# A change to a kernel

A Trainium2 kernel in Tile for eight cores. Each change is traced through the code before it is run; then its result is given, and at the end why.

## The inputs

From the reference program:

~~~python
kernel_name = 'mk_decoder_postln_d1_seqx_r4_7557f7'
~~~

The reference program's inputs, by name, type and shape, before any split over the cores:

~~~text
x: bfloat16 [16, 128, 1024]
ctx_4096: bfloat16 [16, 128, 1024]
L0_attn_w_q: bfloat16 [1024, 1024]
L0_attn_w_k: bfloat16 [1024, 1024]
L0_attn_w_v: bfloat16 [1024, 1024]
L0_attn_w_out: bfloat16 [1024, 1024]
L0_xattn_weight: bfloat16 [128, 128, 3]
L0_ffn_w_gate: bfloat16 [2752, 1024]
L0_ffn_w_up: bfloat16 [2752, 1024]
L0_ffn_w_down: bfloat16 [1024, 2752]
~~~

## The kernel

This version passes the check below.

~~~python
import numpy as np
import ml_dtypes
import concourse.bass as bass
import concourse.tile as tile
from concourse import mybir
BF = mybir.dt.bfloat16
F32 = mybir.dt.float32
ALU = mybir.AluOpType
ACT = mybir.ActivationFunctionType
AX = mybir.AxisListType
MAGIC = 12582912.0
SH8 = ("core_a", "core_b", "hbm")
NR = 8
I_DIM = 2752
IS = I_DIM // NR
NB = 22
def input_shard_spec():
    return {
        "x": (SH8, None, None),
        "ctx_4096": (SH8, None, None),
        "L0_attn_w_q": (SH8, None),
        "L0_attn_w_k": (SH8, None),
        "L0_attn_w_v": (SH8, None),
        "L0_attn_w_out": (SH8, None),
        "L0_ffn_w_gate": (SH8, None),
        "L0_ffn_w_up": (SH8, None),
        "L0_ffn_w_down": (SH8, None),
    }
def _consts():
    ident = np.eye(128, dtype=np.float32)
    perm = np.zeros((128, 128), np.float32)
    for h in range(2):
        for half in range(2):
            for f in range(32):
                perm[h * 64 + 2 * f + half, h * 64 + half * 32 + f] = 1.0
    inv = 1.0 / 10000.0 ** (np.arange(0, 64, 2, dtype=np.float32) / 64)
    ang = np.arange(128, dtype=np.float32)[:, None] * inv[None, :]
    c, s = np.cos(ang), np.sin(ang)
    mask = np.where(np.tril(np.ones((128, 128), bool)), 0.0, -1e9).astype(np.float32)
    blob = np.concatenate([ident, perm, c, c, -s, s, mask], axis=1)
    return blob.astype(ml_dtypes.bfloat16)
class Sched:
    def __init__(self):
        self.ops, self.idx, self.rings, self.pools = [], {}, {}, {}
    def op(self, name, engs, fn=None, deps=(), alloc=(), free=(), lat=0.0, bias=0.0):
        assert name not in self.idx, name
        self.idx[name] = len(self.ops)
        self.ops.append(dict(name=name, engs=engs, fn=fn, deps=list(deps), alloc=list(alloc), free=list(free), lat=lat, bias=bias))
        return name
    def run(self, xlat=0.13):
        ops, idx = self.ops, self.idx
        n = len(ops)
        deps = [[idx[d] for d in o["deps"]] for o in ops]
        succ = [[] for _ in range(n)]
        for i, ds in enumerate(deps):
            for d in ds:
                succ[d].append(i)
        prio = [None] * n
        def pr(i):
            if prio[i] is None:
                prio[i] = min(ops[i]["engs"].values()) + ops[i]["lat"] + ops[i]["bias"] + max([pr(j) + 0.1 for j in succ[i]], default=0.0)
            return prio[i]
        for i in range(n):
            pr(i)
        start, end, used = [None] * n, [None] * n, [None] * n
        slot = {}
        owner = {p: [None] * k for p, k in list(self.rings.items()) + list(self.pools.items())}
        cnt = {p: 0 for p in self.rings}
        fre = {}
        engs = sorted({e for o in ops for e in o["engs"]})
        eng_t = {e: 0.0 for e in engs}
        pend = set(range(n))
        freed_at = {}
        t = 0.0
        def can_alloc(o, t):
            c2, taken = dict(cnt), {}
            got = []
            for p, key in o["alloc"]:
                if p in self.rings:
                    sl = c2[p] % self.rings[p]
                    c2[p] += 1
                    if owner[p][sl] is not None and freed_at.get(owner[p][sl], 1e18) > t:
                        return None
                else:
                    sl = None
                    for q in range(self.pools[p]):
                        if (p, q) not in taken and (owner[p][q] is None or freed_at.get(owner[p][q], 1e18) <= t):
                            sl = q
                            break
                    if sl is None:
                        return None
                    taken[(p, sl)] = 1
                got.append((p, key, sl))
            return got, c2
        while pend:
            best = None
            nxt = 1e18
            for e in engs:
                if eng_t[e] > t + 1e-9:
                    nxt = min(nxt, eng_t[e])
            cands = []
            for i in pend:
                o = ops[i]
                if any(end[d] is None for d in deps[i]):
                    continue
                r = {}
                for e in o["engs"]:
                    rt = 0.0
                    for d in deps[i]:
                        l = ops[d]["lat"] + (0.0 if used[d] == e and e == "PE" else xlat)
                        rt = max(rt, end[d] + l)
                    r[e] = rt
                for e, rt in r.items():
                    if rt > t + 1e-9:
                        nxt = min(nxt, rt)
                    elif eng_t[e] <= t + 1e-9:
                        cands.append((-rt if e == "DMA" else prio[i], e, i))
            cands.sort(key=lambda c: (-c[0], c[2]))
            for _, e, i in cands:
                o = ops[i]
                if e not in o["engs"]:
                    continue
                if len(o["engs"]) > 1:
                    fin = {x: max(eng_t[x], t) + dd for x, dd in o["engs"].items()}
                    if fin[e] > min(fin.values()) + 1e-9:
                        continue
                g = can_alloc(o, t)
                if g is None:
                    continue
                best = (e, i, g)
                break
            if best is None:
                for v in freed_at.values():
                    if v > t + 1e-9:
                        nxt = min(nxt, v)
                if nxt > 1e17:
                    raise RuntimeError("stuck: " + str([ops[i]["name"] for i in pend][:20]))
                t = nxt
                continue
            e, i, (got, c2) = best
            cnt.update(c2)
            for p, key, sl in got:
                owner[p][sl] = key
                slot[key] = sl
                freed_at.pop(key, None)
            start[i], used[i] = t, e
            end[i] = t + ops[i]["engs"][e]
            eng_t[e] = end[i]
            for key in ops[i]["free"]:
                freed_at[key] = end[i] + xlat
            pend.discard(i)
        self.start, self.end, self.used, self.slot = start, end, used, slot
        order = sorted(range(n), key=lambda i: (start[i], i))
        return order
    def emit(self):
        for i in self.run():
            o = self.ops[i]
            if o["fn"] is not None:
                o["fn"](self.used[i])
def kernel(tc, ins, outs):
    nc = tc.nc
    G = [list(range(8))]
    out = outs[0]
    consts_d = nc.inline_tensor(_consts(), name="kconsts")
    with tc.tile_pool(name="main", bufs=1) as pool, \
         tc.psum_pool(name="pmm", bufs=4) as pmm, \
         tc.psum_pool(name="ptr", bufs=2) as ptr, \
         tc.psum_pool(name="psc", bufs=2) as psc:
        def T(off, shape, dt, name):
            return pool.tile(shape, dt, name=name, offset=off)
        class Bump:
            def __init__(self, start, end):
                self.p, self.end = start, end
            def __call__(self, shape, dt, name):
                n = int(np.prod(shape[1:])) * (2 if dt == BF else 4)
                n = (n + 31) // 32 * 32
                off = self.p
                self.p += n
                assert self.p <= self.end, (name, self.p, self.end)
                return T(off, shape, dt, name)
        O_A, O_WO, O_WG, O_WU, O_R, END = 0, 49152, 65536, 109568, 153600, 212992
        R = Bump(O_R, END)
        cst = R([128, 512], BF, "cst")
        ident, perm = cst[:, 0:128], cst[:, 128:256]
        cos64, sinns, maskc = cst[:, 256:320], cst[:, 320:384], cst[:, 384:512]
        wcT = R([128, 3, 128], BF, "wcT")
        onesf = R([128, 128], F32, "onesf")
        nhalf = R([128, 8], F32, "nhalf")
        magic = R([128, 8], F32, "magic")
        small = R([128, 64], F32, "small")
        st = [R([128, 80], F32, f"st{t}") for t in range(2)]
        p_xs = R.p
        xs = R([128, 2, 1024], BF, "xs")
        p_S = R.p
        S = R([128, 2, 3, 1024], BF, "S")
        p_gT = R.p
        gT = R([128, 8, IS], BF, "gT")
        uT = R([128, 8, IS], BF, "uT")
        dT = R([128, NB, 128], BF, "dT")
        R([128, 64], BF, "padT")
        p_x1 = R.p
        x1 = R([128, 2, 1026], BF, "x1")
        p_xT = R.p
        xT = [R([128, 8, 128], BF, f"xT{t}") for t in range(2)]
        p_qk = R.p
        qk = [[R([128, 1024], BF, f"qk{t}{i}") for i in range(2)] for t in range(2)]
        p_v = R.p
        v65 = [R([128, 16, 65], BF, f"v{t}") for t in range(2)]
        raw = [R([128, 512], BF, f"raw{i}") for i in range(2)]
        simt = [R([128, 24], F32, f"simt{b}") for b in range(2)]
        Wg = Bump(O_WG, O_WU)
        rq = Wg([128, 1024], BF, "rq")
        rk = Wg([128, 1024], BF, "rk")
        rv = Wg([128, 1024], BF, "rv")
        ro = Wg([128, 1024], BF, "ro")
        rg = Wg([128, 3, 1024], BF, "rg")
        oq = Wg([128, 8, 128], BF, "oq")
        ok = Wg([128, 8, 128], BF, "ok")
        ov = Wg([128, 8, 128], BF, "ov")
        oo = Wg([128, 8, 128], BF, "oo")
        scr = Wg([128, 2048], BF, "scr")
        U = Bump(O_WU, O_R)
        rd = U([128, I_DIM], BF, "rd")
        ru = U([128, 3, 1024], BF, "ru")
        rc = U([128, 384], BF, "rc")
        ar = [U([128, 512], BF, f"ar{i}") for i in range(2)]
        E = [U([128, 3, 8, 128], BF, f"E{b}") for b in range(2)]
        ctx = U([128, 2, 1024], BF, "ctx")
        e2 = [U([128, 1026], BF, f"e2_{b}") for b in range(2)]
        ee = [U([128, 1026], BF, f"ee_{b}") for b in range(2)]
        sq = [U([128, 40], F32, f"sq{b}") for b in range(2)]
        den = [U([128, 24], F32, f"den{b}") for b in range(2)]
        onesb = U([128, 2], BF, "onesb")
        sumsrc = U([16, 8], F32, "sumsrc")
        sumall = U([16, 8, 8], F32, "sumall")
        dummy = U([128, 8], F32, "dummy")
        wq = T(O_A, [128, 8, 1024], BF, "wq")
        wk = T(O_A + 16384, [128, 8, 1024], BF, "wk")
        wv = T(O_A + 32768, [128, 8, 1024], BF, "wv")
        wo = T(O_WO, [128, 8, 1024], BF, "wo")
        SYNC = mybir.DependencyInfo(mybir.DependencyClass.Sync, mybir.DependencyReason.DATA)
        def after(dma, ins):
            tc.add_manual_dep(dma.ins, ins.ins.name, SYNC, reason="load order")
        def cp(e, o, i):
            return (nc.vector.tensor_copy if e == "DVE" else nc.scalar.copy)(o, i)
        lz = {}
        def lazy(name, off, shape, dt):
            if name not in lz:
                lz[name] = T(off, shape, dt, name)
            return lz[name]
        def qkT(t, i):
            return lazy(f"qkT{t}{i}", O_A + t * 16384 + i * 2048, [128, 8, 128], BF)
        def Pb(t, g):
            return lazy(f"Pb{t}{g}", O_A + t * 16384 + 4096 + g * 2048, [128, 8, 128], BF)
        def PT(t, g):
            return lazy(f"PT{t}{g}", O_A + t * 16384 + 8192 + g * 2048, [128, 8, 128], BF)
        def ao(t):
            return lazy(f"ao{t}", O_A + t * 16384 + 12288, [128, 1024], BF)
        def aoT(t):
            return lazy(f"aoT{t}", O_A + t * 16384 + 14336, [128, 8, 128], BF)
        def Ft(t):
            return lazy(f"F{t}", O_A + 32768 + t * 6144, [128, 3, 1024], BF)
        def x2(t):
            return lazy(f"x2_{t}", (p_xT, p_qk)[t], [128, 1024], F32)
        def xqT(t):
            return lazy(f"xqT{t}", p_qk + 4096 + t * 2048, [128, 8, 128], BF)
        def zt(t):
            return lazy(f"z{t}", (O_A, p_v)[t], [128, 1024], F32)
        def xq(t):
            return lazy(f"xq{t}", (O_A + 4096, p_v + 4160)[t], [128, 1024], BF)
        def sg(t):
            return lazy(f"sg{t}", (p_gT, O_WO)[t], [128, I_DIM], BF)
        def hs(t):
            return lazy(f"hs{t}", p_S + t * 5504, [128, I_DIM], BF)
        def hqT(t):
            return lazy(f"hqT{t}", p_gT + 5504 + t * 5632, [128, NB, 128], BF)
        def hf(b):
            return lazy(f"hf{b}", O_WO + 5504 + b * 4096, [128, 1024], F32)
        def hqc(b):
            return lazy(f"hqc{b}", p_x1 + b * 2048, [128, 1024], BF)
        def y2(t):
            return lazy(f"y2_{t}", (p_v, O_WU)[t], [128, 1024], F32)
        def yo(t):
            return lazy(f"yo{t}", p_xs + t * 2048, [128, 1024], BF)
        wgl = lambda: lazy("wg", O_WG, [128, 8, 8, IS], BF)
        wul = lambda: lazy("wu", O_WU, [128, 8, 8, IS], BF)
        wdl = lambda: lazy("wd", O_A, [128, 8, NB, 128], BF)
        outv = out.rearrange("(r t) p e -> t p r e", t=2)
        PS = {}
        cc = {}
        hold = {}
        sn = sinns.rearrange("p (s f) -> p s f", s=2)
        scl, inv, scl127 = small[:, 16:19], small[:, 20:23], small[:, 28:31]
        rcv = rc[:].rearrange("o (c k) -> o k c", k=3)
        Z = Sched()
        Z.rings = dict(pmm=4, ptr=2, psc=2)
        Z.pools = dict(raw=2, hf=2, hqc=2)
        op = Z.op
        A1, D1 = "ACT", "DVE"
        EV = {"ACT": 0.9, "DVE": 0.6}
        EVS = {"ACT": 0.62, "DVE": 0.42}
        def send(c, i, dst, src, dview=None, sview=None):
            inc = c.remote_dma_broadcast_einops(dst[:] if dview is None else dview, src[:].rearrange("p a b -> p (a b)") if sview is None else sview, remote_sem=c.sems[i], repeat="R p f -> S p R f")
            c.wait_inc(c.sems[i], inc, acquire=[dst[:]])
        def tr8(key, src, idn):
            ps = ptr.tile([128, 8, 128], BF, name="tr")
            PS[key] = ps
            for k in range(8):
                nc.tensor.transpose(ps[:, k, :], src[:, k * 128:(k + 1) * 128], idn)
        def op_tr8(name, srcf, idn, dstf, deps, evdeps=(), engs=None, free=(), dur=0.53):
            op(name + ".t", {"PE": dur}, lambda e: tr8(name, srcf(), idn), deps, alloc=[("ptr", name)])
            op(name, engs or EV, lambda e: hold.__setitem__(name, cp(e, dstf(), PS[name][:])), [name + ".t", *evdeps], free=[name, *free])
        def slotN(w, n, k):
            return w[:].rearrange("p r (k o) -> p k r o", k=8)[:, k, n * 4:(n + 1) * 4, :]
        def proj(key, lhs, w, n, extra=None):
            ps = pmm.tile([128, 512], F32, name="mm")
            PS[key] = ps
            for k in range(8):
                nc.tensor.matmul(ps[:], lhs[:, k, :], slotN(w, n, k), start=(k == 0), stop=(k == 7 and extra is None))
            if extra is not None:
                nc.tensor.matmul(ps[:], ident, extra, start=False, stop=True)
        def gatedma(j, dmas, dep=None):
            gi = nc.gpsimd.memset(dummy[:, j:j + 1], 0.0)
            if dep is not None:
                after(gi, hold[dep])
            for i, (o, src) in enumerate(dmas):
                d_ = nc.sync.dma_start(out=o, in_=src)
                if i == 0:
                    after(d_, gi)
        op("L.rq", {"DMA": 0.76}, None, [], lat=1.4)
        op("L.cst", {"DMA": 0.4}, None, ["L.rq"], lat=1.4)
        op("L.xs", {"DMA": 1.6}, None, ["L.rq"], lat=1.4)
        op("L.rk", {"DMA": 0.8}, None, ["L.xs"], lat=1.4)
        op_tr8("tr_q", lambda: rq, perm, lambda: oq[:], ["L.rq", "L.cst"], engs={D1: 0.6}, dur=0.86)
        def snd(name, fn, deps, dur, region=()):
            op("T." + name, {"POOL": 0.3}, lambda e: fn(), [*deps, *region])
            op("S." + name, {"DMA": dur}, None, ["T." + name], lat=0.3)
        snd("q", lambda: send(cc["A"], 0, wq, oq), ["tr_q"], 5.83)
        op("G0", {"POOL": 0.1}, lambda e: gatedma(0, [(ctx[:], ins["ctx_4096"].rearrange("b s e -> s b e")), (rv[:], ins["L0_attn_w_v"][:, :])]), ["T.q"])
        op("L.ctx", {"DMA": 1.56}, None, ["G0"], lat=1.6)
        op("L.rv", {"DMA": 0.79}, None, ["L.ctx"], lat=1.6)
        for t in range(2):
            op_tr8(f"xT{t}", lambda t=t: xs[:, t], ident, lambda t=t: xT[t][:], ["L.xs", "L.cst"], dur=0.86)
        op_tr8("tr_k", lambda: rk, perm, lambda: ok[:], ["L.rk"], engs={D1: 0.6}, dur=0.86)
        snd("k", lambda: send(cc["A"], 1, wk, ok), ["tr_k", "L.rv"], 5.83)
        fl = []
        for (w, r) in (("L0_ffn_w_gate", rg), ("L0_ffn_w_up", ru)):
            fl.append((r[:, 0:2, :], ins[w][0:256, :].rearrange("(a p) e -> p a e", p=128)))
            fl.append((r[0:88, 2, :], ins[w][256:344, :]))
        fl += [(rd[:], ins["L0_ffn_w_down"][:, :]), (ro[:], ins["L0_attn_w_out"][:, :]), (rc[:], ins["L0_xattn_weight"].rearrange("o c k -> o (c k)"))]
        op("G1", {"POOL": 0.1}, lambda e: gatedma(1, fl), ["T.k"])
        op("L.rg", {"DMA": 2.1}, None, ["G1"], lat=1.6)
        op("L.ru", {"DMA": 2.1}, None, ["L.rg"], lat=1.6)
        op("L.rd", {"DMA": 2.1}, None, ["L.ru"], lat=1.6)
        op("L.ro", {"DMA": 0.8}, None, ["L.rd"], lat=1.6)
        op("L.rc", {"DMA": 0.3}, None, ["L.ro"], lat=1.6)
        op_tr8("tr_v", lambda: rv, ident, lambda: ov[:], ["L.rv"])
        def send_v():
            gi = nc.gpsimd.memset(dummy[:, 2:3], 0.0)
            after(gi, hold["q00.c"])
            send(cc["A"], 2, wv, ov)
        op("T.v", {"POOL": 0.3}, lambda e: send_v(), ["tr_v", "q00.c"])
        op("S.v", {"DMA": 5.83}, None, ["T.v", "L.rc"], lat=0.3)
        op_tr8("tr_o", lambda: ro, ident, lambda: oo[:], ["L.ro"])
        snd("o", lambda: send(cc["A"], 4, wo, oo), ["tr_o", "T.v"], 5.83)
        def rope(t, i, n, sl):
            r4 = raw[sl][:].rearrange("p (h s f) -> p h s f", h=8, s=2)
            a4 = ar[sl][:].rearrange("p (h s f) -> p h s f", h=8, s=2)
            o3 = qk[t][i][:, n * 512:(n + 1) * 512]
            for s_ in range(2):
                nc.vector.tensor_tensor(a4[:, :, s_, :], r4[:, :, 1 - s_, :], sn[:, s_, :].unsqueeze(1).to_broadcast([128, 8, 32]), ALU.mult)
            nc.vector.tensor_tensor(o3.rearrange("p (h f) -> p h f", h=8), raw[sl][:].rearrange("p (h f) -> p h f", h=8), cos64.unsqueeze(1).to_broadcast([128, 8, 64]), ALU.mult)
            nc.vector.tensor_tensor(o3, o3, ar[sl][:], ALU.add)
        for t in range(2):
            for i in range(2):
                for n in range(2):
                    nm = f"{'qk'[i]}{t}{n}"
                    op(nm + ".m", {"PE": 2.1}, lambda e, nm=nm, t=t, i=i, n=n: proj(nm, xT[t], (wq, wk)[i], n), ["S." + "qk"[i], f"xT{t}"], alloc=[("pmm", nm)])
                    op(nm + ".c", {A1: 0.48, D1: 0.6}, lambda e, nm=nm: hold.__setitem__(nm + ".c", cp(e, raw[Z.slot[nm + "r"]][:], PS[nm][:])), [nm + ".m"], alloc=[("raw", nm + "r")], free=[nm])
                    op(nm, {D1: 1.2}, lambda e, nm=nm, t=t, i=i, n=n: rope(t, i, n, Z.slot[nm + "r"]), [nm + ".c"], free=[nm + "r"])
            for n in range(2):
                nm = f"v{t}{n}"
                op(nm + ".m", {"PE": 2.1}, lambda e, nm=nm, t=t, n=n: proj(nm, xT[t], wv, n), ["S.v", f"xT{t}"], alloc=[("pmm", nm)])
                op(nm, {A1: 0.48, D1: 0.6}, lambda e, nm=nm, t=t, n=n: cp(e, v65[t][:, n * 8:(n + 1) * 8, 0:64], PS[nm][:].rearrange("p (h d) -> p h d", d=64)), [nm + ".m"], free=[nm])
        def tr_gu(nm, r, kk):
            ps = ptr.tile([128, 2, IS], BF, name="tr")
            PS[nm] = ps
            for j in range(2):
                k = kk * 2 + j
                for a in range(2):
                    nc.tensor.transpose(ps[:, j, a * 128:(a + 1) * 128], r[:, a, k * 128:(k + 1) * 128], ident)
                nc.tensor.transpose(ps[:, j, 256:344], r[0:88, 2, k * 128:(k + 1) * 128], ident[0:88, 0:88])
        for w, r, dst in (("g", rg, gT), ("u", ru, uT)):
            for kk in range(4):
                nm = f"tr_{w}{kk}"
                op(nm + ".t", {"PE": 0.6}, lambda e, nm=nm, r=r, kk=kk: tr_gu(nm, r, kk), ["L.r" + w], alloc=[("ptr", nm)])
                op(nm, EVS, lambda e, nm=nm, dst=dst, kk=kk: cp(e, dst[:, kk * 2:kk * 2 + 2, :], PS[nm][:]), [nm + ".t"], free=[nm])
        def tr_nb(nm, src, b0, nb):
            ps = ptr.tile([128, 8, 128], BF, name="tr")
            PS[nm] = ps
            for j in range(nb):
                i = b0 + j
                w = 128 if i < 21 else 64
                nc.tensor.transpose(ps[0:w, j, :], src[:, i * 128 - src_off(src):i * 128 - src_off(src) + w], ident)
        soff = {}
        src_off = lambda s_: soff.get(id(s_), 0)
        def ev_nb(e, nm, dst, b0, nb):
            m = min(nb, 21 - b0)
            cp(e, dst[:, b0:b0 + m, :], PS[nm][:, 0:m, :])
            if m < nb:
                cp(e, dst[0:64, 21, :], PS[nm][0:64, m, :])
        BL = ((0, 8), (8, 8), (16, 6))
        for b0, nb in BL:
            nm = f"tr_d{b0}"
            op(nm + ".t", {"PE": 0.53}, lambda e, nm=nm, b0=b0, nb=nb: tr_nb(nm, rd, b0, nb), ["L.rd"], alloc=[("ptr", nm)])
            op(nm, EV, lambda e, nm=nm, b0=b0, nb=nb: ev_nb(e, nm, dT, b0, nb), [nm + ".t"], free=[nm])
        def asum(e, src, j, np_, w):
            if e == A1:
                nc.scalar.activation(scr[0:np_, 0:w], src, ACT.Abs, accum_out=small[0:np_, j:j + 1])
            else:
                nc.vector.tensor_reduce(small[0:np_, j:j + 1], src, axis=AX.X, op=ALU.add, apply_absolute_value=True)
        sumops = []
        for w, r, j in (("g", rg, 0), ("u", ru, 3)):
            for a in range(3):
                np_ = 128 if a < 2 else 88
                sumops.append(op(f"as_{w}{a}", {A1: 1.1, D1: 1.12}, lambda e, r=r, j=j, a=a, np_=np_: asum(e, r[0:np_, a, :], j + a, np_, 1024), ["L.r" + w]))
        for a in range(2):
            sumops.append(op(f"as_d{a}", {A1: 1.4, D1: 1.47}, lambda e, a=a: asum(e, rd[:, a * 1376:(a + 1) * 1376], 6 + a, 128, 1376), ["L.rd"]))
        def sum_mm():
            ps = pmm.tile([128, 512], F32, name="mm")
            PS["sum"] = ps
            nc.tensor.matmul(ps[0:16, 0:8], onesf[:, 0:16], small[:, 0:8], start=True, stop=True)
        op("sum.m", {"PE": 0.2}, lambda e: sum_mm(), sumops, alloc=[("pmm", "sum")])
        op("sum", {D1: 0.1}, lambda e: nc.vector.tensor_copy(sumsrc[:], PS["sum"][0:16, 0:8]), ["sum.m"], free=["sum"])
        def send_s():
            send(cc["A"], 3, sumall, sumsrc, sumall[:], sumsrc[:])
            hold["cmA"].__exit__(None, None, None)
        snd("s", send_s, ["sum", "T.o"], 0.1)
        Z.ops[Z.idx["S.s"]]["lat"] = 1.8
        def tot_mm():
            ps = pmm.tile([128, 512], F32, name="mm")
            PS["tot"] = ps
            nc.tensor.matmul(ps[:, 0:64], onesf[0:16, :], sumall[:].rearrange("p r f -> p (r f)"), start=True, stop=True)
        def scale_():
            nc.vector.tensor_reduce(small[:, 8:16], PS["tot"][:, 0:64].rearrange("p (r f) -> p f r", f=8), axis=AX.X, op=ALU.add)
            nc.vector.tensor_reduce(small[:, 16:18], small[:, 8:14].rearrange("p (a b) -> p a b", b=3), axis=AX.X, op=ALU.add)
            nc.vector.tensor_reduce(small[:, 18:19], small[:, 14:16], axis=AX.X, op=ALU.add)
            nc.vector.tensor_scalar(scl, scl, 1.0 / (16.0 * I_DIM * 1024), 1e-5, ALU.mult, ALU.max)
            nc.vector.reciprocal(inv, scl)
            nc.vector.tensor_scalar(scl127, scl, 1.0 / 127.0, None, ALU.mult)
        op("tot.m", {"PE": 0.2}, lambda e: tot_mm(), ["S.s"], alloc=[("pmm", "tot")])
        op("scale", {D1: 0.9}, lambda e: scale_(), ["tot.m"], free=["tot"])
        def tern(dst, j):
            flat = dst[:].rearrange("p a b -> p (a b)")
            nc.vector.tensor_scalar(flat, flat, inv[:, j:j + 1], 192.0, ALU.mult, ALU.add)
            nc.vector.tensor_scalar(flat, flat, 191.0, 193.0, ALU.max, ALU.min)
            nc.vector.tensor_scalar(flat, flat, 192.0, None, ALU.subtract)
        op("tern_g", {D1: 2.7}, lambda e: tern(gT, 0), ["scale"] + [f"tr_g{k}" for k in range(4)])
        op("tern_u", {D1: 2.7}, lambda e: tern(uT, 1), ["scale"] + [f"tr_u{k}" for k in range(4)])
        op("tern_d", {D1: 2.7}, lambda e: tern(dT, 2), ["scale"] + [f"tr_d{b}" for b, _ in BL])
        def bcast1(dst, src, dview, sview):
            cm = tc.collective(replica_groups=G, shared_outs=[dst[:]], sems=1)
            c = cm.__enter__()
            send(c, 0, dst, src, dview, sview)
            cm.__exit__(None, None, None)
        flatw = lambda w: w[:].rearrange("p r k i -> p r (k i)")
        snd("g", lambda: bcast1(wgl(), gT, flatw(wgl()), None), ["tern_g", "T.s"], 15.7,
            ["tr_q", "tr_k", "tr_v", "tr_o", "S.o", "as_g0", "as_g1", "as_g2", "as_u0", "as_u1", "as_u2", "as_d0", "as_d1"])
        def ctx_p1(b):
            nc.vector.tensor_tensor(e2[b][:, 1:1025], ctx[:, b], ctx[:, b], ALU.mult)
        def ctx_p2(b):
            nc.vector.tensor_tensor(ee[b][:, 1:1024], ctx[:, b, 0:1023], ctx[:, b, 1:1024], ALU.mult)
        def ctx_sums(b):
            ps = pmm.tile([128, 512], F32, name="mm")
            PS[f"cs{b}"] = ps
            for q, (src, sh) in enumerate(((e2[b], 0), (e2[b], 1), (e2[b], 2), (ee[b], 0), (ee[b], 1))):
                for j in range(8):
                    nc.tensor.matmul(ps[:, q * 8 + j:q * 8 + j + 1], src[:, sh + j * 128: sh + j * 128 + 128], onesb[:, 0:1], start=True, stop=True)
        def ctx_den(b):
            s_, d_ = simt[b], den[b]
            nc.vector.tensor_scalar(s_[:], s_[:], 1e-8, None, ALU.max)
            nc.vector.tensor_tensor(d_[:].rearrange("p (q j) -> p q j", q=3), s_[:].rearrange("p (q j) -> p q j", q=3), s_[:, 8:16].unsqueeze(1).to_broadcast([128, 3, 8]), ALU.mult)
            nc.vector.reciprocal(d_[:], d_[:])
            for q, o in ((0, 24), (1, 8), (2, 32)):
                nc.vector.tensor_tensor(s_[:, q * 8:q * 8 + 8], sq[b][:, o:o + 8], d_[:, q * 8:q * 8 + 8], ALU.mult)
        def ctx_E(e, b, k):
            bounds = [0] + [min(128, -(-(128 * (g + 1) - k) // 3)) for g in range(3)]
            for g in range(3):
                lo, hi = bounds[g], bounds[g + 1]
                nc.gpsimd.tensor_copy(E[b][:, k, :, lo:hi], simt[b][:, g * 8:g * 8 + 8].unsqueeze(2).to_broadcast([128, 8, hi - lo]))
        for b in range(2):
            op(f"cp1{b}", {D1: 0.6}, lambda e, b=b: ctx_p1(b), ["L.ctx"])
            op(f"cp2{b}", {D1: 0.6}, lambda e, b=b: ctx_p2(b), ["L.ctx"])
            op(f"cs{b}.m", {"PE": 0.8}, lambda e, b=b: ctx_sums(b), [f"cp1{b}", f"cp2{b}"], alloc=[("pmm", f"cs{b}")])
            op(f"cs{b}", {D1: 0.12}, lambda e, b=b: nc.vector.tensor_copy(sq[b][:], PS[f"cs{b}"][:, 0:40]), [f"cs{b}.m"], free=[f"cs{b}"])
            op(f"csq{b}", {A1: 0.12 + (1.28 if b == 0 else 0)}, lambda e, b=b: nc.scalar.activation(simt[b][:], sq[b][:, 0:24], ACT.Sqrt), [f"cs{b}"] + (["csq0"] if b else []), bias=30.0)
            op(f"cden{b}", {D1: 0.9}, lambda e, b=b: ctx_den(b), [f"csq{b}"])
            for k in range(3):
                op(f"E{b}{k}", {"POOL": 1.25}, lambda e, b=b, k=k: ctx_E(e, b, k), [f"cden{b}"])
                def cS(nm, b, k):
                    ps = ptr.tile([128, 8, 128], BF, name="tr")
                    PS[nm] = ps
                    for j in range(8):
                        nc.tensor.transpose(ps[:, j, :], E[b][:, k, j, :], ident)
                nm = f"S{b}{k}"
                op(nm + ".t", {"PE": 0.53}, lambda e, nm=nm, b=b, k=k: cS(nm, b, k), [f"E{b}{k}"], alloc=[("ptr", nm)])
                op(nm, EV, lambda e, nm=nm, b=b, k=k: cp(e, S[:, b, k, :], PS[nm][:].rearrange("p a b -> p (a b)")), [nm + ".t"], free=[nm])
        def wc_t():
            ps = ptr.tile([128, 8, 128], BF, name="tr")
            PS["wc"] = ps
            for k in range(3):
                nc.tensor.transpose(ps[:, k, :], rcv[:, k, :], ident)
        op("wc.t", {"PE": 0.2}, lambda e: wc_t(), ["L.rc"], alloc=[("ptr", "wc")])
        op("wc", {A1: 0.4, D1: 0.27}, lambda e: cp(e, wcT[:], PS["wc"][:, 0:3, :]), ["wc.t"], free=["wc"])
        def sc_mm(t, g):
            qT, kT = qkT(t, 0), qkT(t, 1)
            pss = []
            for par in range(2):
                ps = psc.tile([128, 4, 128], F32, name="sc")
                nc.tensor.matmul(ps[:], ident, maskc.unsqueeze(1).to_broadcast([128, 4, 128]), start=True, stop=False)
                PS[f"sc{t}{g}{par}"] = ps
                pss.append(ps)
            for j in range(4):
                for par in range(2):
                    p0 = par * 64
                    blk = g * 4 + j
                    nc.tensor.matmul(pss[par][:, j, :], qT[p0:p0 + 64, blk, :], kT[p0:p0 + 64, blk, :], start=False, stop=(j == 3))
        def sc_max(t, g, par):
            c0 = (g * 2 + par) * 4
            nc.vector.tensor_reduce(st[t][:, c0:c0 + 4], PS[f"sc{t}{g}{par}"][:], axis=AX.X, op=ALU.max)
            nc.vector.tensor_scalar(st[t][:, 16 + c0:16 + c0 + 4], st[t][:, c0:c0 + 4], -0.125, None, ALU.mult)
        def sc_exp(t, g, par):
            c0 = (g * 2 + par) * 4
            P4 = Pb(t, g)[:].rearrange("p (j two) k -> p j two k", two=2)
            for j in range(4):
                nc.scalar.activation(P4[:, j, par, :], PS[f"sc{t}{g}{par}"][:, j, :], ACT.Exp, bias=st[t][:, 16 + c0 + j:16 + c0 + j + 1], scale=0.125)
        def av_mm(t, g, hh):
            po = pmm.tile([128, 512], F32, name="mm")
            PS[f"av{t}{g}{hh}"] = po
            pov = po[:, 0:260].rearrange("p (h d) -> p h d", d=65)
            for h in range(4):
                nc.tensor.matmul(pov[:, h, :], PT(t, g)[:, hh * 4 + h, :], v65[t][:, g * 8 + hh * 4 + h, :], start=True, stop=True)
        def av_n(t, g, hh):
            pov = PS[f"av{t}{g}{hh}"][:, 0:260].rearrange("p (h d) -> p h d", d=65)
            h0 = g * 8 + hh * 4
            rinv = st[t][:, 32 + h0:32 + h0 + 4]
            nc.vector.reciprocal(rinv, pov[:, :, 64])
            nc.vector.tensor_tensor(ao(t)[:, h0 * 64:(h0 + 4) * 64].rearrange("p (h d) -> p h d", d=64), pov[:, :, 0:64], rinv.unsqueeze(2).to_broadcast([128, 4, 64]), ALU.mult)
        wqd = [f"q{t}{n}.m" for t in range(2) for n in range(2)]
        wkd = [f"k{t}{n}.m" for t in range(2) for n in range(2)]
        wvd = [f"v{t}{n}.m" for t in range(2) for n in range(2)]
        for t in range(2):
            reg = (wqd, wkd)[t]
            for i in range(2):
                w = "qk"[i]
                op_tr8(f"{w}T{t}", lambda t=t, i=i: qk[t][i], ident, lambda t=t, i=i: qkT(t, i)[:], [f"{w}{t}0", f"{w}{t}1"], evdeps=reg)
            for g in range(2):
                op(f"sc{t}{g}.m", {"PE": 1.05}, lambda e, t=t, g=g: sc_mm(t, g), [f"qT{t}", f"kT{t}"], alloc=[("psc", f"sc{t}{g}0"), ("psc", f"sc{t}{g}1")])
                for par in range(2):
                    op(f"mx{t}{g}{par}", {D1: 0.8}, lambda e, t=t, g=g, par=par: sc_max(t, g, par), [f"sc{t}{g}.m"])
                    op(f"ex{t}{g}{par}", {A1: 1.0}, lambda e, t=t, g=g, par=par: sc_exp(t, g, par), [f"mx{t}{g}{par}", "csq1"], free=[f"sc{t}{g}{par}"])
                op_tr8(f"PT{t}{g}", lambda t=t, g=g: Pb(t, g)[:].rearrange("p h k -> p (h k)"), ident, lambda t=t, g=g: PT(t, g)[:], [f"ex{t}{g}0", f"ex{t}{g}1"])
                for hh in range(2):
                    op(f"av{t}{g}{hh}.m", {"PE": 0.24}, lambda e, t=t, g=g, hh=hh: av_mm(t, g, hh), [f"PT{t}{g}", f"v{t}{g}"], alloc=[("pmm", f"av{t}{g}{hh}")])
                    op(f"av{t}{g}{hh}", {D1: 0.55}, lambda e, t=t, g=g, hh=hh: av_n(t, g, hh), [f"av{t}{g}{hh}.m"], free=[f"av{t}{g}{hh}"])
            op_tr8(f"aoT{t}", lambda t=t: ao(t), ident, lambda t=t: aoT(t)[:], [f"av{t}{g}{hh}" for g in range(2) for hh in range(2)])
        def op_ln(pre, t, srcf, dstf, srcdeps, outdeps, frees):
            s_ = st[t]
            for n in range(2):
                op(f"{pre}bn{n}", {D1: 0.62}, lambda e, n=n: nc.vector.bn_stats(s_[:, 48 + 6 * n:54 + 6 * n], srcf(n)), [srcdeps[n]])
            mv = s_[:, 60:62]
            def agg():
                nc.vector.bn_aggr(mv, s_[:, 48:60])
                nc.vector.tensor_scalar(s_[:, 62:63], mv[:, 1:2], 1e-5, None, ALU.add)
            op(f"{pre}agg", {D1: 0.3}, lambda e: agg(), [f"{pre}bn0", f"{pre}bn1"])
            op(f"{pre}pow", {"POOL": 0.51}, lambda e: nc.gpsimd.tensor_tensor(s_[:, 63:64], s_[:, 62:63], nhalf[:, 0:1], ALU.pow), [f"{pre}agg"])
            op(f"{pre}nmr", {D1: 0.14}, lambda e: nc.vector.tensor_scalar(s_[:, 64:65], mv[:, 0:1], s_[:, 63:64], -1.0, ALU.mult, ALU.mult), [f"{pre}pow"])
            op(f"{pre}o1", {A1: 0.66}, lambda e: nc.scalar.activation(dstf()[:, 512:1024], srcf(1), ACT.Identity, bias=s_[:, 64:65], scale=s_[:, 63:64]), [f"{pre}nmr", *outdeps], free=[frees[1]] if frees else [])
            op(f"{pre}o0", {D1: 0.72}, lambda e: nc.vector.tensor_scalar(dstf()[:, 0:512], srcf(0), mv[:, 0:1], s_[:, 63:64], ALU.subtract, ALU.mult), [f"{pre}pow", *outdeps], free=[frees[0]] if frees else [])
        def conv_mm(nm, t, n):
            ps = pmm.tile([128, 512], F32, name="mm")
            PS[nm] = ps
            for k in range(3):
                nc.tensor.matmul(ps[:], wcT[:, k, :], Ft(t)[:, k, n * 512:(n + 1) * 512], start=(k == 0), stop=False)
            nc.tensor.matmul(ps[:], ident, x1[:, t, 1 + n * 512:1 + (n + 1) * 512], start=False, stop=True)
        for t in range(2):
            for n in range(2):
                nm = f"wo{t}{n}"
                op(nm, {"PE": 2.36}, lambda e, nm=nm, t=t, n=n: proj(nm, aoT(t), wo, n, xs[:, t, n * 512:(n + 1) * 512]), ["S.o", f"aoT{t}"], alloc=[("pmm", nm)])
            op_ln(f"A{t}", t, lambda n, t=t: PS[f"wo{t}{n}"][:], lambda t=t: x1[:, t, 1:1025], [f"wo{t}0", f"wo{t}1"], [], [f"wo{t}0", f"wo{t}1"])
            for k in range(3):
                op(f"F{t}{k}", {D1: 0.62}, lambda e, t=t, k=k: nc.vector.tensor_tensor(Ft(t)[:, k, :], x1[:, t, k:k + 1024], S[:, t, k, :], ALU.mult), [f"A{t}o0", f"A{t}o1", f"S{t}{k}", *wvd])
            for n in range(2):
                nm = f"cv{t}{n}"
                op(nm, {"PE": 1.07}, lambda e, nm=nm, t=t, n=n: conv_mm(nm, t, n), [f"F{t}0", f"F{t}1", f"F{t}2", "wc"], alloc=[("pmm", nm)])
            x2d = (["k00.m", "k01.m", "k10.m", "k11.m", *wqd, *wvd], ["qT0.t", "kT0.t"])[t]
            op_ln(f"C{t}", t, lambda n, t=t: PS[f"cv{t}{n}"][:], lambda t=t: x2(t), [f"cv{t}0", f"cv{t}1"], x2d, [f"cv{t}0", f"cv{t}1"])
            def qsc(t):
                am, sc = st[t][:, 65:66], st[t][:, 66:67]
                nc.vector.tensor_reduce(am, x2(t)[:], axis=AX.X, op=ALU.max, apply_absolute_value=True)
                nc.vector.tensor_scalar(am, am, 1e-5, None, ALU.max)
                nc.vector.reciprocal(sc, am)
                nc.vector.tensor_scalar(sc, sc, 127.0, None, ALU.mult)
            op(f"qs{t}", {D1: 1.6}, lambda e, t=t: qsc(t), [f"C{t}o0", f"C{t}o1"])
            zd = ([f"sc0{g}.m" for g in range(2)] + ["PT00.t", "PT01.t"], [f"av1{g}{hh}.m" for g in range(2) for hh in range(2)] + [f"av0{g}{hh}.m" for g in range(2) for hh in range(2)] + [f"{w}{tt}{n}" for w in "qk" for tt in range(2) for n in range(2)])[t]
            op(f"zA{t}", {A1: 0.66}, lambda e, t=t: nc.scalar.activation(zt(t)[:, 512:1024], x2(t)[:, 512:1024], ACT.Identity, bias=magic[:, 0:1], scale=st[t][:, 66:67]), [f"qs{t}", *zd])
            op(f"zD{t}", {D1: 0.4}, lambda e, t=t: nc.vector.tensor_scalar(zt(t)[:, 0:512], x2(t)[:, 0:512], st[t][:, 66:67], MAGIC, ALU.mult, ALU.add), [f"qs{t}", *zd])
            for n in range(2):
                op(f"xq{t}{n}", {D1: 0.35}, lambda e, t=t, n=n: nc.vector.tensor_scalar(xq(t)[:, n * 512:(n + 1) * 512], zt(t)[:, n * 512:(n + 1) * 512], MAGIC, 127.0, ALU.subtract, ALU.min), [f"z{'DA'[n]}{t}"])
            op(f"dq{t}", {D1: 0.14}, lambda e, t=t: nc.vector.tensor_scalar(st[t][:, 68:70], scl127[:, 0:2], st[t][:, 65:66], None, ALU.mult), [f"qs{t}", "scale"])
            op_tr8(f"xqT{t}", lambda t=t: xq(t), ident, lambda t=t: xqT(t)[:], [f"xq{t}0", f"xq{t}1"], evdeps=["qT1.t", "kT1.t"])
        snd("u", lambda: bcast1(wul(), uT, flatw(wul()), None), ["tern_u", "S.g"], 15.7,
            [f"tr_d{b}" for b, _ in BL] + [f"S{b}{k}" for b in range(2) for k in range(3)] + ["wc"] + [f"{w}{t}{n}" for w in "qk" for t in range(2) for n in range(2)] + ["scale"])
        snd("d", lambda: bcast1(wdl(), dT, flatw(wdl()), None), ["tern_d", "S.u"], 16.0,
            ["cv10", "cv11", "wo10", "wo11", "xqT0"])
        def ffn_mm(nm, t, wf, r):
            ps = pmm.tile([128, 512], F32, name="mm")
            PS[nm] = ps
            for k in range(8):
                nc.tensor.matmul(ps[:, 0:IS], xqT(t)[:, k, :], wf()[:, r, k, :], start=(k == 0), stop=(k == 7))
        def up_ev(nm, t, r):
            hv = hs(t)[:, r * IS:(r + 1) * IS]
            nc.vector.scalar_tensor_tensor(hv, PS[nm][:, 0:IS], st[t][:, 69:70], sg(t)[:, r * IS:(r + 1) * IS], ALU.mult, ALU.mult)
            nc.vector.tensor_reduce(st[t][:, r:r + 1], hv, axis=AX.X, op=ALU.max, apply_absolute_value=True)
        for t in range(2):
            for r in range(8):
                nm = f"ga{t}{r}"
                sgd = (["S.g"], ["wo10", "wo11"])[t]
                op(nm + ".m", {"PE": 1.41}, lambda e, nm=nm, t=t, r=r: ffn_mm(nm, t, wgl, r), ["S.g", f"xqT{t}"], alloc=[("pmm", nm)])
                op(nm, {A1: 0.45 + (1.28 if t == 0 and r == 0 else 0)}, lambda e, nm=nm, t=t, r=r: nc.scalar.activation(sg(t)[:, r * IS:(r + 1) * IS], PS[nm][:, 0:IS], ACT.Silu, scale=st[t][:, 68:69]), [nm + ".m", f"dq{t}", *sgd, "ex110", "ex111"], free=[nm])
            for r in range(8):
                nm = f"up{t}{r}"
                op(nm + ".m", {"PE": 1.41}, lambda e, nm=nm, t=t, r=r: ffn_mm(nm, t, wul, r), ["S.u", f"xqT{t}"], alloc=[("pmm", nm)])
                op(nm, {D1: 1.05}, lambda e, nm=nm, t=t, r=r: up_ev(nm, t, r), [nm + ".m", f"ga{t}{r}", "F10", "F11", "F12", "F00", "F01", "F02"], free=[nm])
            def rs(t):
                am, sc, dq = st[t][:, 8:9], st[t][:, 9:10], st[t][:, 10:11]
                nc.vector.tensor_reduce(am, st[t][:, 0:8], axis=AX.X, op=ALU.max)
                nc.vector.tensor_scalar(am, am, 1e-5, None, ALU.max)
                nc.vector.reciprocal(sc, am)
                nc.vector.tensor_scalar(sc, sc, 127.0, None, ALU.mult)
                nc.vector.tensor_scalar(dq, scl127[:, 2:3], am, None, ALU.mult)
                nc.vector.memset(hqT(t)[64:128, 21, :], 0.0)
            op(f"rs{t}", {D1: 0.8}, lambda e, t=t: rs(t), [f"up{t}{r}" for r in range(8)] + ["S.d", "S.u"])
            for b0, nb in BL:
                w = min(I_DIM, (b0 + nb) * 128) - b0 * 128
                kh, kc = f"hf{t}{b0}", f"hc{t}{b0}"
                def rq1(e, t, b0, w, kh):
                    sc = st[t][:, 9:10]
                    dst, src = hf(Z.slot[kh])[:, 0:w], hs(t)[:, b0 * 128:b0 * 128 + w]
                    if e == A1:
                        nc.scalar.activation(dst, src, ACT.Identity, bias=magic[:, 0:1], scale=sc)
                    else:
                        nc.vector.tensor_scalar(dst, src, sc, MAGIC, ALU.mult, ALU.add)
                def rq3(nm, kc, b0, nb):
                    ps = ptr.tile([128, 8, 128], BF, name="tr")
                    PS[nm] = ps
                    for j in range(nb):
                        ww = 128 if b0 + j < 21 else 64
                        nc.tensor.transpose(ps[0:ww, j, :], hqc(Z.slot[kc])[:, j * 128:j * 128 + ww], ident)
                nm = f"hq{t}{b0}"
                op(f"r1{t}{b0}", {A1: 1.1, D1: 0.7}, lambda e, t=t, b0=b0, w=w, kh=kh: rq1(e, t, b0, w, kh), [f"rs{t}", "wo10", "wo11"], alloc=[("hf", kh)])
                op(f"r2{t}{b0}", {D1: 0.62}, lambda e, t=t, b0=b0, w=w, kh=kh, kc=kc: nc.vector.tensor_scalar(hqc(Z.slot[kc])[:, 0:w], hf(Z.slot[kh])[:, 0:w], MAGIC, 127.0, ALU.subtract, ALU.min), [f"r1{t}{b0}", "cv10", "cv11", "F10", "F11", "F12"], alloc=[("hqc", kc)], free=[kh])
                op(nm + ".t", {"PE": 0.53}, lambda e, nm=nm, kc=kc, b0=b0, nb=nb: rq3(nm, kc, b0, nb), [f"r2{t}{b0}"], alloc=[("ptr", nm)], free=[kc])
                op(nm, EV, lambda e, nm=nm, t=t, b0=b0, nb=nb: ev_nb(e, nm, hqT(t), b0, nb), [nm + ".t"], free=[nm])
            def down(nm, t, n, i0, i1):
                if i0 == 0:
                    PS[nm] = pmm.tile([128, 512], F32, name="mm")
                for i in range(i0, i1):
                    nc.tensor.matmul(PS[nm][:], hqT(t)[:, i, :], wdl()[:, n * 4:(n + 1) * 4, i, :], start=(i == 0), stop=(i == NB - 1))
            for n in range(2):
                nm = f"dn{t}{n}"
                prev = None
                for b0, nb in BL:
                    d_ = [f"hq{t}{b0}", "S.d"] + ([prev] if prev else [])
                    prev = op(f"{nm}.{b0}", {"PE": 0.263 * nb}, lambda e, nm=nm, t=t, n=n, b0=b0, nb=nb: down(nm, t, n, b0, b0 + nb), d_, alloc=[("pmm", nm)] if b0 == 0 else [])
                y2d = ([f"av{tt}{g}{hh}.m" for tt in range(2) for g in range(2) for hh in range(2)] + ["xq10", "xq11", "zA1", "zD1"], [f"up{tt}{r}.m" for tt in range(2) for r in range(8)])[t]
                op(f"y{t}{n}", {D1: 0.7}, lambda e, nm=nm, t=t, n=n: nc.vector.scalar_tensor_tensor(y2(t)[:, n * 512:(n + 1) * 512], PS[nm][:], st[t][:, 10:11], x2(t)[:, n * 512:(n + 1) * 512], ALU.mult, ALU.add), [prev, *y2d], free=[nm])
            op_ln(f"Y{t}", t, lambda n, t=t: y2(t)[:, n * 512:(n + 1) * 512], lambda t=t: yo(t), [f"y{t}0", f"y{t}1"], ["wo10", "wo11"], None)
            def fin(t):
                ya = lazy(f"yall{t}", O_WG + t * 16384, [128, 8, 1024], BF)
                bcast1(ya, yo(t), ya[:], yo(t)[:])
                nc.sync.dma_start(out=outv[t], in_=ya[:])
            snd(f"y{t}", lambda t=t: fin(t), [f"Y{t}o0", f"Y{t}o1", "S.d"] + (["S.y0"] if t else []) + [f"ga{tt}{r}.m" for tt in range(2) for r in range(8)], 5.83)
            op(f"O{t}", {"DMA": 6.3}, None, [f"S.y{t}"], lat=1.5)
        ETS = {mybir.EngineType.PE, mybir.EngineType.Activation, mybir.EngineType.DVE, mybir.EngineType.SP, mybir.EngineType.Pool}
        with tc.manual_schedule(engines=ETS):
            nc.sync.dma_start(out=rq[:], in_=ins["L0_attn_w_q"][:, :])
            nc.scalar.dma_start(out=cst[:], in_=consts_d[:, :])
            nc.sync.dma_start(out=xs[:], in_=ins["x"].rearrange("b s e -> s b e"))
            nc.scalar.dma_start(out=rk[:], in_=ins["L0_attn_w_k"][:, :])
            nc.vector.memset(onesf[:], 1.0)
            nc.vector.memset(nhalf[:], -0.5)
            nc.vector.memset(magic[:], MAGIC)
            nc.vector.memset(small[:], 0.0)
            nc.vector.memset(dT[64:128, 21, :], 0.0)
            nc.vector.memset(onesb[:], 1.0)
            for b in range(2):
                nc.vector.memset(e2[b][:, 0:1], 0.0)
                nc.vector.memset(e2[b][:, 1025:1026], 0.0)
                nc.vector.memset(ee[b][:, 0:1], 0.0)
                nc.vector.memset(ee[b][:, 1024:1026], 0.0)
                nc.vector.memset(x1[:, b, 0:1], 0.0)
                nc.vector.memset(x1[:, b, 1025:1026], 0.0)
                nc.vector.memset(v65[b][:, :, 64:65], 1.0)
            hold["cmA"] = tc.collective(replica_groups=G, shared_outs=[wq[:], wk[:], wv[:], wo[:], sumall[:]], sems=5)
            cc["A"] = hold["cmA"].__enter__()
            Z.emit()
~~~

## The check

Each version is built for the chip and then run in the instruction-level simulator with its race detector on. The run must end, and the outputs must be finite and agree with the reference within bounds. A version can fail by a data race, a semaphore race, a deadlock, NaN or inf, wrong values, a read of memory that it has not written, or a refusal by the build. The simulator fills memory that was never written with NaN and refuses most reads of bytes that still belong to an earlier tile. Tile gives a tile its slot at its first write; tiles of one tag take their slots in the order in which the code first writes them, while other ready work may be reordered; a deadlock over slots is found when the kernel is built. The race detector takes semaphore waits and drains, with what follows from them, as order. Queue order serves between TensorE's matmuls and transposes, except in the row-tile case below; on another engine it does not order a compute instruction's write after an earlier compute instruction's read, whatever the distance. It also counts as data races, when nothing orders them, two engines on one PSUM bank and 32-partition quadrant, reads included; two matmuls from different row tiles of one tiling mode into one bank and quadrant; and two Pool instructions in which different Q7 cores both read or both write the same 16 partitions, the cores being counted from each operand's start partition. A wait on an engine's compute instruction covers its earlier compute instructions. Most reads of SBUF or PSUM bytes last written under another tensor's name are refused, padding included.

## Change 1, to the kernel above

~~~diff
--- before.py
+++ after.py
@@ -3,6 +3,8 @@
 import concourse.bass as bass
 import concourse.tile as tile
 from concourse import mybir
+from concourse import replica_groups as rg_
+from concourse.libnrt import PhysicalAddress
 BF = mybir.dt.bfloat16
 F32 = mybir.dt.float32
 ALU = mybir.AluOpType
@@ -678,7 +680,16 @@
             op_ln(f"Y{t}", t, lambda n, t=t: y2(t)[:, n * 512:(n + 1) * 512], lambda t=t: yo(t), [f"y{t}0", f"y{t}1"], ["wo10", "wo11"], None)
             def fin(t):
                 ya = lazy(f"yall{t}", O_WG + t * 16384, [128, 8, 1024], BF)
-                bcast1(ya, yo(t), ya[:], yo(t)[:])
+                with tc.collective(replica_groups=G, shared_outs=[ya[:]], sems=1) as c:
+                    for arm in tc.SwitchCoreId([mybir.EngineType.Pool], n=128):
+                        rank = arm.logical % 8
+                        base = arm.logical - rank
+                        p0 = rg_.logical_to_physical_core_id(base, arm.node_id_4)
+                        masks = [rg_.get_dma_mask_from_physical(rg_.logical_to_physical_core_id(base + r, arm.node_id_4), p0) for r in range(8)]
+                        pa = PhysicalAddress.from_phys(p0, node_id=arm.node_id_4)
+                        c.remote_dma(ya[:, rank, :], yo(t)[:], remote_sem=c.sems[0], pid=pa.pnc, routing_id=pa.rid, dma_engine_mask=masks[rank])
+                        if rank == 0:
+                            c.wait_inc(c.sems[0], sum(bin(m).count("1") for m in masks), acquire=[ya[:]])
                 nc.sync.dma_start(out=outv[t], in_=ya[:])
             snd(f"y{t}", lambda t=t: fin(t), [f"Y{t}o0", f"Y{t}o1", "S.d"] + (["S.y0"] if t else []) + [f"ga{tt}{r}.m" for tt in range(2) for r in range(8)], 5.83)
             op(f"O{t}", {"DMA": 6.3}, None, [f"S.y{t}"], lat=1.5)
~~~

### Trace

1. The hunks in order.
   - Hunk 1 adds two imports, `rg_` and `PhysicalAddress`. No buffer is touched.
   - Hunk 2 is in `fin(t)`. It replaces `bcast1(ya, yo(t), ya[:], yo(t)[:])` with a collective holding one semaphore, `shared_outs=[ya[:]]`, and a switch on the Pool engine over 128 core numbers. Each arm issues one `c.remote_dma` from `yo(t)` into `ya[:, rank, :]`; only some arms carry `c.wait_inc`. The store `nc.sync.dma_start(out=outv[t], in_=ya[:])` stays, outside the switch. No pool tag or PSUM bank changes.

2. Hunk 1: the names are used only in the new arm code, and `rg_` collides with neither `rg` (the gate shard) nor `G`. The bodies of the helpers are not printed. Closed.

3. Operands of the new DMA. `ya` is `[128, 8, 1024]` BF at `O_WG + t * 16384`. One row takes 8 * 1024 * 2 = 16384 bytes, so t=0 covers 65536 to 81920 and t=1 covers 81920 to 98304. `ya[:, rank, :]` is `[128, 1024]`, 2048 bytes per partition at offset rank * 2048. `yo(t)` is `[128, 1024]` BF. Shapes and dtypes match, dim 0 steps partitions, and both sides are SBUF. The operands are legal as written.

4. Destination of each arm.
   - Logical core 0: `rank = 0`, `base = 0`, and `p0` is the physical id of core 0. The destination is core 0 itself, slot 0.
   - Logical core 3: `rank = 3`, `base = 0`, the same `p0`. The destination is core 0, slot 3.
   - Logical core 7: `rank = 7`, destination core 0, slot 7.
   - Logical core 8 would have `base = 8` and send to the first core of its own group of eight.

   `pid=pa.pnc, routing_id=pa.rid` are taken from `p0` in every arm. Eight writes therefore land in core 0's `ya`, one slot each and disjoint, and none lands in the `ya` of cores 1 to 7. The removed call had `repeat="R p f -> S p R f"`, which gave every core all eight slots.

5. Is the count on core 0 met? The wait asks for `sum(bin(m).count("1") for m in masks)`, where `masks[r]` belongs to the sender with rank r. Each sender uses `dma_engine_mask=masks[rank]`, so the same eight masks are on both sides. The Trainium skill states that each participating DMA engine posts its +1 behind its own data, so a sum over set bits fits eight sends if each set bit is one engine posting one increment. How `remote_dma` handles the increment is not printed. No disagreement appears on core 0.

6. Could cores 1 to 7 hang? Their arms have no wait, because `if rank == 0:` guards it. Their `c.sems[0]` gets no remote increment and nothing printed waits on it. Core 0's wait depends only on the senders, each of which issues without that wait. No cycle appears from the printed lines; the exit of the collective is not printed.

7. Can the sends overwrite core 0's `ya` region while it is still read as `wg`? The bytes were `wg`, at 65536 to 109568. The schedule op `T.y{t}` depends on all `ga{tt}{r}.m`, the readers of `wgl()`. Readiness on the other core is for the collective's declaration `shared_outs=[ya[:]]`, as it was with `bcast1`. The slots of t=1 do not meet those of t=0. No fault on core 0 follows from the printed lines.

8. The store. `nc.sync.dma_start(out=outv[t], in_=ya[:])` is outside `for arm in tc.SwitchCoreId(...)` and after the `with`, so every core executes it. Who wrote `ya` on core 3 before that read? By step 4, only senders with destination `p0` write any `ya`, and for base 0 that is core 0. A search for another writer of `yall{t}` finds none: `lazy` only names the tile, and no memset or copy targets it. Even core 3's own slot 3 is sent away rather than copied locally.

9. What do those bytes hold on core 3? For t=0, row bytes 65536 to 81920 were last written by the broadcast into `wgl()`, `lazy("wg", O_WG, [128, 8, 8, IS], BF)`, of 8 * 8 * 344 * 2 = 44032 bytes. All 16384 bytes of `yall0` lie inside it. They were filled as gate weights in `S.g` and never rewritten. The read names `yall0`, while the bytes belong to `wg`. The check refuses most reads of bytes last written under another tensor's name.

10. Could the acquire change this? `acquire=[ya[:]]` stands in the arms with rank 0 only. On the other cores the instruction is not in the path taken, and an acquire moves no data in any case. Declaring `shared_outs` also moves none. Could the read be harmless because only core 0's result matters? Which cores' outputs are compared is not printed, but the refusal is met at the read, before any comparison. If the read were let through, cores 1 to 7 would store gate values of -1, 0 and 1, finite and wrong.

11. Could the build refuse first? A switch on Pool inside `tc.manual_schedule` and a wait in some arms only depend on builder code that is not printed. No printed line decides against it.

12. A second look at t=1: `yall1` spans 81920 to 98304, still below 65536 + 44032 = 109568, so it has the same fault. It comes later, since `T.y1` depends on `S.y0`.

13. Weighing. The certain fault is the store of `ya` on cores 1 to 7, whose bytes no core writes and which still hold `wg`. It occurs on every schedule and first at t=0. A builder refusal over the arms is only possible, and wrong values would follow only if the stale read were tolerated. The forecast is a refused read of another tile's data.

Verdict before the run: it reads memory that it has not written, or goes out of bounds (chance of passing: 9 in 100).

### Result

The version read memory that it had not written, or went out of bounds.

~~~text
concourse.bass_interp.WorkerFailure: Worker process crashed during simulation: 2 (exit code 1)
Worker 2 raised RuntimeError: Attempt to read data for sbuf tensor yall0_1585 (id: 106) accessed memory that's potentially conflicting with
- wg_820 (line 172, id: 71)
~~~

## Why change 1 failed

Another version passed the same check. Against the failing version:

~~~diff
--- before.py
+++ after.py
@@ -679,19 +679,25 @@
                 op(f"y{t}{n}", {D1: 0.7}, lambda e, nm=nm, t=t, n=n: nc.vector.scalar_tensor_tensor(y2(t)[:, n * 512:(n + 1) * 512], PS[nm][:], st[t][:, 10:11], x2(t)[:, n * 512:(n + 1) * 512], ALU.mult, ALU.add), [prev, *y2d], free=[nm])
             op_ln(f"Y{t}", t, lambda n, t=t: y2(t)[:, n * 512:(n + 1) * 512], lambda t=t: yo(t), [f"y{t}0", f"y{t}1"], ["wo10", "wo11"], None)
             def fin(t):
-                ya = lazy(f"yall{t}", O_WG + t * 16384, [128, 8, 1024], BF)
-                with tc.collective(replica_groups=G, shared_outs=[ya[:]], sems=1) as c:
-                    for arm in tc.SwitchCoreId([mybir.EngineType.Pool], n=128):
-                        rank = arm.logical % 8
-                        base = arm.logical - rank
-                        p0 = rg_.logical_to_physical_core_id(base, arm.node_id_4)
-                        masks = [rg_.get_dma_mask_from_physical(rg_.logical_to_physical_core_id(base + r, arm.node_id_4), p0) for r in range(8)]
-                        pa = PhysicalAddress.from_phys(p0, node_id=arm.node_id_4)
-                        c.remote_dma(ya[:, rank, :], yo(t)[:], remote_sem=c.sems[0], pid=pa.pnc, routing_id=pa.rid, dma_engine_mask=masks[rank])
-                        if rank == 0:
-                            c.wait_inc(c.sems[0], sum(bin(m).count("1") for m in masks), acquire=[ya[:]])
-                nc.sync.dma_start(out=outv[t], in_=ya[:])
-            snd(f"y{t}", lambda t=t: fin(t), [f"Y{t}o0", f"Y{t}o1", "S.d"] + (["S.y0"] if t else []) + [f"ga{tt}{r}.m" for tt in range(2) for r in range(8)], 5.83)
+                if t == 0:
+                    yall = [lazy(f"yall{i}", O_WG + i * 16384, [128, 8, 1024], BF) for i in range(2)]
+                    hold["cmY"] = tc.collective(replica_groups=G, shared_outs=[y[:] for y in yall], sems=2)
+                    cc["Y"] = hold["cmY"].__enter__()
+                ya, c = lz[f"yall{t}"], cc["Y"]
+                for arm in tc.SwitchCoreId([mybir.EngineType.Pool], n=128):
+                    rank = arm.logical % 8
+                    base = arm.logical - rank
+                    p0 = rg_.logical_to_physical_core_id(base, arm.node_id_4)
+                    masks = [rg_.get_dma_mask_from_physical(rg_.logical_to_physical_core_id(base + r, arm.node_id_4), p0) for r in range(8)]
+                    pa = PhysicalAddress.from_phys(p0, node_id=arm.node_id_4)
+                    c.remote_dma(ya[:, rank, :], yo(t)[:], remote_sem=c.sems[t], pid=pa.pnc, routing_id=pa.rid, dma_engine_mask=masks[rank])
+                    if rank == 0:
+                        c.wait_inc(c.sems[t], sum(bin(m).count("1") for m in masks), acquire=[ya[:]])
+                if t == 1:
+                    hold["cmY"].__exit__(None, None, None)
+                with tc.If(hold["pid"] == 0):
+                    nc.sync.dma_start(out=outv[t], in_=ya[:])
+            snd(f"y{t}", lambda t=t: fin(t), [f"Y{t}o0", f"Y{t}o1", "S.d"] + (["T.y0"] if t else []) + [f"ga{tt}{r}.m" for tt in range(2) for r in range(8)], 1.5)
             op(f"O{t}", {"DMA": 6.3}, None, [f"S.y{t}"], lat=1.5)
         ETS = {mybir.EngineType.PE, mybir.EngineType.Activation, mybir.EngineType.DVE, mybir.EngineType.SP, mybir.EngineType.Pool}
         with tc.manual_schedule(engines=ETS):
@@ -713,6 +719,7 @@
                 nc.vector.memset(x1[:, b, 0:1], 0.0)
                 nc.vector.memset(x1[:, b, 1025:1026], 0.0)
                 nc.vector.memset(v65[b][:, :, 64:65], 1.0)
+            hold["pid"] = nc.sync.partition_id()
             hold["cmA"] = tc.collective(replica_groups=G, shared_outs=[wq[:], wk[:], wv[:], wo[:], sumall[:]], sems=5)
             cc["A"] = hold["cmA"].__enter__()
             Z.emit()
~~~

The rule comes from the check and the message: most reads of bytes last written under another tensor's name are refused, and this store's read is one of them.

In every arm `p0` is the physical id of `base`, so all eight `c.remote_dma(ya[:, rank, :], yo(t)[:], ...)` land on the group's first core. The removed `bcast1` filled `ya` on every core. The store `nc.sync.dma_start(out=outv[t], in_=ya[:])` still stands after the switch, so all eight cores execute it.

`c.wait_inc` sits in the rank-0 arms. A reader after the join waits for the largest count over the arms, but the join pads the other arms up to it. Cores 1 to 7 are thus released without any data. There `yall0`, bytes 65536 to 81920, still lies inside `wg`, 65536 to 109568. The message names that pair on worker 2, which is core 1.

The repair sets `hold["pid"] = nc.sync.partition_id()` and puts the store under `with tc.If(hold["pid"] == 0):`. This cures the fault, since only the core that received the slots reads them. The merged collective `cmY` is not needed for this by anything printed; that variant was not run.

On a chip cores 1 to 7 would store ternary gate weights. Whether that spoils the result depends on whether `out` is shared or compared per core, which is not printed.

The trace in hindsight. The forecast was right. Steps 4, 8 and 9 decided it: one destination, a store on all cores, bytes still owned by `wg` (8 * 8 * 344 * 2 = 44032, correct).

Step 6 is false in "nothing printed waits on it": the store after the join waits for the largest count over the arms, and the join pads cores 1 to 7 up to it. Its finding of no hang survives.

Step 10 is false in "the instruction is not in the path taken": `wait_inc` by default executes nothing and is a declaration.

Step 5 rested on unprinted increment handling. The result settles step 11: the build accepted the switch. The t=1 fault of step 12 was not run to; the passing version guards both stores with the same `tc.If`.

To carry over. When a broadcast to all cores becomes sends to one core, check that every later read of the destination is confined to that core; a wait declared in one arm does not keep the other cores from reading after the join.
